# A change to a kernel

A Trainium2 kernel in raw Bass. Each change is traced through the code before it is run; then its result is given, and at the end why.

## The inputs

From the reference program:

~~~python
kernel_name = 'mk_dlrm_tower_d1_rec_r8_99ea77'
~~~

The reference program's inputs, by name, type and shape:

~~~text
r_dense_features: float32 [512, 128]
ids: int32 [512, 26]
tbl_0: float32 [1250, 128]
tbl_1: float32 [12500, 128]
tbl_2: float32 [1000, 128]
tbl_3: float32 [1000, 128]
tbl_4: float32 [1000, 128]
tbl_5: float32 [1250, 128]
tbl_6: float32 [12500, 128]
tbl_7: float32 [125000, 128]
tbl_8: float32 [12500, 128]
tbl_9: float32 [1000, 128]
tbl_10: float32 [1000, 128]
tbl_11: float32 [1250, 128]
tbl_12: float32 [12500, 128]
tbl_13: float32 [12500, 128]
tbl_14: float32 [1250, 128]
tbl_15: float32 [1250, 128]
tbl_16: float32 [1250, 128]
tbl_17: float32 [1000, 128]
tbl_18: float32 [1000, 128]
tbl_19: float32 [1250, 128]
tbl_20: float32 [1000, 128]
tbl_21: float32 [12500, 128]
tbl_22: float32 [1000, 128]
tbl_23: float32 [1250, 128]
tbl_24: float32 [1250, 128]
tbl_25: float32 [1250, 128]
W_top1: float32 [607, 512]
b_top1: float32 [512]
W_top2: float32 [512, 256]
b_top2: float32 [256]
W_top3: float32 [256, 1]
~~~

## The kernel

This version passes the check below.

~~~python
import concourse.bass as bass
from concourse import mybir
from contextlib import ExitStack
P = 128
B, D = 512, 128
TABLES = 26
F = TABLES + 1
TILES = B // P
S, Q = 4, 32
BLOCK = 32
PER_DMA = P // BLOCK
BLOCKS = B // BLOCK
R = P // BLOCK
E = Q // R
ONEHOT = [2, 0, 5, 3, 4, 9, 10, 17, 18, 20, 22]
SHARED = 1
NOH = len(ONEHOT)
ROWS = [1000] + [1250] * 2 + [1000] * 8
GROUPS = [(0,), (1, 2), (3, 4), (5, 6)]
PAIRS_OF_LAST = [(7, 8), (9, 10)]
LAST = PAIRS_OF_LAST[0] + PAIRS_OF_LAST[1]
HALF_B = B // 2
CHUNKS = [8] + [10] * 2 + [8] * 8
LAST_K = [rows - P * (chunks - 1) for rows, chunks in zip(ROWS, CHUNKS)]
MAX_CHUNKS = max(CHUNKS)
EDGE = 96
GROUP_CHUNKS = [CHUNKS[g[0]] for g in GROUPS]
GROUP_START = [sum(GROUP_CHUNKS[:g]) for g in range(len(GROUPS) + 1)]
LAST_CHUNKS = CHUNKS[LAST[0]]
HALF_START = [GROUP_START[-1], GROUP_START[-1] + LAST_CHUNKS]
PIECES = [[(0, 2), (2, 4), (4, 8)]] + [[(0, 5), (5, 10)]] * 2 + [[(0, 8)]] * 8
PIECE_ORDER = [(i, k) for g in GROUPS + PAIRS_OF_LAST for k in range(len(PIECES[g[0]])) for i in g]
OH_BUFS, ID_BUFS = 8, 3
SPREAD = 3
OUT_GROUPS = len(GROUPS)
OUT_TILE = [OUT_GROUPS + 2, OUT_GROUPS + 4, OUT_GROUPS + 5]
RING = 36
RING_AT = []
for chunks in CHUNKS:
    at = RING_AT[-1] + CHUNKS[len(RING_AT) - 1] if RING_AT else 0
    RING_AT.append(at if at + chunks <= RING else 0)
BEFORE = [max((j for j in range(i) if RING_AT[j] < RING_AT[i] + CHUNKS[i] and RING_AT[i] < RING_AT[j] + CHUNKS[j]),
              default=None) for i in range(NOH)]
EDGE_CHUNKS = [RING_AT[i] + CHUNKS[i] - 1 for i in range(NOH)
               if not any(RING_AT[j] <= RING_AT[i] + CHUNKS[i] - 1 < RING_AT[j] + CHUNKS[j] for j in range(i))]
GATHERED = [t for t in range(TABLES) if t not in ONEHOT]
GATHERED.insert(3, ONEHOT[SHARED])
NGA = len(GATHERED)
NWIDE = 4
LOOKUPS = ONEHOT
LAST_SLOT = LAST[0] - 1
IN_SLOTS = ONEHOT[:SHARED] + ONEHOT[SHARED + 1:LAST[0]] + [ONEHOT[pair[j]] for j in range(2) for pair in PAIRS_OF_LAST]
SLOTS = [t + 1 for t in IN_SLOTS] + [0] + [t + 1 for t in GATHERED]
DENSE_SLOT = NOH - 1
DMAS = NGA // PER_DMA - 1
TILE_DMAS = NWIDE + R * DMAS
WIDE_SLOT = DENSE_SLOT + 1
GATHER_SLOT = WIDE_SLOT + NWIDE
SHARED_SLOT = WIDE_SLOT + NWIDE - 1
UNIT_DMAS = [NWIDE, NWIDE, NWIDE - 1, NWIDE - 1]
assert DMAS == NWIDE - 1
ROW_BUFS = 7
FP = 32
G1 = F - 1
PAIRS = F * (F - 1) // 2
PAIR_CHUNKS = 3
PC = PAIRS // PAIR_CHUNKS
H1, H2 = 512, 256
M1, M2 = H1 // P, H2 // P
BANK = 512
PACK = 5
STARTS = range(1, F - 1, PACK)
def rectangle(a):
    return [(f, g) for g in range(a, min(a + PACK, F)) for f in range(a)]
def diagonal(n):
    return [(a + i, a + i + n) for a in STARTS for i in range(PACK - n)]
PACKED = {}
ORDER = []
for part, members in ([(("rectangle", a), rectangle(a)) for a in (*STARTS, F - 1)]
                      + [(("diagonal", n), diagonal(n)) for n in range(1, PACK)]):
    PACKED[part] = len(ORDER)
    ORDER += members
assert len(ORDER) == len(set(ORDER)) == PAIRS
LATE = 14
ACT_CHUNKS = {1: 2, 2: 2, 3: 1}
PACED = 27
UNITS = []
for tile in range(TILES):
    UNITS.append((tile, None, 0, UNIT_DMAS[tile]))
    for r in range(R):
        UNITS.append((tile, r, NWIDE + r * DMAS, DMAS))
tile, r, first, count = UNITS.pop()
UNITS += [(tile, r, first, count - 1), (tile, r, first + count - 1, 1)]
NU = len(UNITS)
def units_for(t, r):
    return NU if (t, r) == (TILES - 1, R - 1) else t * (R + 1) + r + 2
def landed(u):
    return 16 * sum(UNITS[v][3] for v in range(u % ROW_BUFS, u + 1, ROW_BUFS))
def tower(nc, ids_gather, ids_oh, dense, tables, gather_tables, w1_dense, w1_pairs, b1, w2, b2, w3, y):
    f32, f32r, i32 = mybir.dt.float32, mybir.dt.float32r, mybir.dt.int32
    ALU, ACT = mybir.AluOpType, mybir.ActivationFunctionType
    with ExitStack() as ctx:
        def sb(name, shape, dt=f32):
            return ctx.enter_context(nc.sbuf_tensor(name, shape, dt))
        def sem(name):
            return ctx.enter_context(nc.semaphore(name))
        ids_sb = sb("ids_sb", [P, TILES + 1, TILE_DMAS], i32)
        index = sb("index", [P, TILES * TILE_DMAS], i32)
        ids_real = sb("ids_real", [P, B], f32r)
        select = sb("select", [P, SPREAD, P], f32r)
        ids_rep = sb("ids_rep", [P, ID_BUFS, 2, B])
        ids_rows = ids_rep[0:SPREAD, ID_BUFS - 1, 0, :].bitcast(i32)
        dense_sb = sb("dense_sb", [P, TILES, D])
        dense_t = dense_sb.rearrange("d t (s q) -> d t s q", s=S)
        rows = sb("rows", [P, ROW_BUFS, NWIDE, D])
        feat = sb("feat", [P, TILES, Q, S, FP])
        ident = sb("ident", [P, P])
        row_no_i = sb("row_no_i", [P, 2, MAX_CHUNKS], i32)
        row_no = sb("row_no", [P, 2, MAX_CHUNKS])
        minus_row_no = sb("minus_row_no", [P, 2, MAX_CHUNKS])
        raw = sb("raw", [P, RING, D])
        hi = sb("hi", [P, RING, D], f32r)
        lo = sb("lo", [P, RING, D], f32r)
        onehot = sb("onehot", [P, OH_BUFS, 2, B], f32r)
        turned = sb("turned", [P, G1, Q])
        packed = sb("packed", [P, PAIRS])
        pairsT = sb("pairsT", [PC, PAIR_CHUNKS, P])
        w1_dense_sb = sb("w1_dense_sb", [P, 2, H1])
        w1_pairs_sb = sb("w1_pairs_sb", [PC, PAIR_CHUNKS, H1])
        w2_sb = sb("w2_sb", [P, M1, H2])
        w3_sb = sb("w3_sb", [P, M2])
        b1_sb = sb("b1_sb", [P, M1])
        b2_sb = sb("b2_sb", [P, M2])
        h1 = sb("h1", [P, M1, P])
        h2 = sb("h2", [P, M2, P])
        y_sb = ids_rep[0:1, 0, 0, :]
        ps = ctx.enter_context(nc.psum_tensor("ps", [P, 8, BANK], f32))
        ps_unit = [ps[:, 0], ps[:, 1]]
        ps_gram = [ps[:, 6:8], ps[:, 2:4]]
        ps_gram_rows = [banks.rearrange("p k (i f) -> p (k i) f", f=FP) for banks in ps_gram]
        ps_zt = ps[:, 4]
        ps_mlp = ps[:, 5]
        ps_lookup = [ps[:, 2 + 2 * (g % 2):2 + 2 * (g % 2) + len(members)] for g, members in enumerate(GROUPS)]
        ps_last = [[ps[:, 2 + 2 * half + j].rearrange("d (i b) -> d i b", i=2) for j in range(2)] for half in range(2)]
        ps_ids = [ps[:, 6], ps[:, 7], ps[:, 3]]
        ps_dense = ps[:, 6]
        h1_sums = [[(ps_mlp, ps_zt)[m // (M1 // 2)][:, m % (M1 // 2) * P:(m % (M1 // 2) + 1) * P] for m in range(M1)]
                   for t in range(TILES - 1)]
        h1_sums.append([bank[:, 0:P] for bank in (*ps_unit, ps_gram[0][:, 1], ps_gram[0][:, 0])])
        ids_landed, ids_rows_landed, dense_landed = sem("ids_landed"), sem("ids_rows_landed"), sem("dense_landed")
        w1_landed, w23_landed = sem("w1_landed"), sem("w23_landed")
        raw_landed = [[sem(f"raw_landed{i}_{k}") for k in range(len(PIECES[i]))] for i in range(NOH)]
        rows_landed = [sem(f"rows_landed{i}") for i in range(ROW_BUFS)]
        ident_ready, edge_ready = sem("ident_ready"), sem("edge_ready")
        row_no_i_ready, row_no_ready, minus_row_no_ready = (sem("row_no_i_ready"), sem("row_no_ready"),
                                                            sem("minus_row_no_ready"))
        index_ready, dense_weights_ready = sem("index_ready"), sem("dense_weights_ready")
        ids_blank = sem("ids_blank")
        ids_real_ready, select_ready, ids_spread, ids_rep_ready = (sem("ids_real_ready"), sem("select_ready"),
                                                                   sem("ids_spread"), sem("ids_rep_ready"))
        ids_rep_landed = [sem(f"ids_rep_landed{g}") for g in range(len(GROUPS) + len(PAIRS_OF_LAST))]
        hi_ready, lo_ready, onehot_ready, onehot_used = (sem("hi_ready"), sem("lo_ready"), sem("onehot_ready"),
                                                         sem("onehot_used"))
        distance_ready, onehot_a_ready = sem("distance_ready"), sem("onehot_a_ready")
        lookup_out, last_out, pass_done = sem("lookup_out"), sem("last_out"), sem("pass_done")
        dense_done, dense_out = sem("dense_done"), sem("dense_out")
        unit_done, unit_out = sem("unit_done"), sem("unit_out")
        gram_done = sem("gram_done")
        turned_ready, packed_v, packed_a = sem("turned_ready"), sem("packed_v"), sem("packed_a")
        zt_done, zt_out = sem("zt_done"), sem("zt_out")
        h1a_done, h1b_done, h1a_out, h1b_out = sem("h1a_done"), sem("h1b_done"), sem("h1a_out"), sem("h1b_out")
        h2a_done, h2b_done, h2a_out, h2b_out = sem("h2a_done"), sem("h2b_done"), sem("h2a_out"), sem("h2b_out")
        gathers_issued = sem("gathers_issued")
        y_done, y_out, y_stored = sem("y_done"), sem("y_out"), sem("y_stored")
        def slot_of_all_rows(slot, b0, b1):
            return feat[:, :, :, :, slot].rearrange("d t q s -> d (t q s)")[:, b0:b1]
        def slot_pairs(a, b0, b1):
            return feat[:, :, :, :, a:a + 2].rearrange("d t q s i -> d (t q s) i")[:, b0:b1]
        def columns(g):
            return slice(HALF_B if SHARED in GROUPS[g] else 0, len(GROUPS[g]) * B)
        def ids_of(g):
            return ids_rep[:, g % ID_BUFS].rearrange("p i b -> p (i b)")[:, columns(g)]
        def onehot_of(g, j):
            return onehot[:, j % OH_BUFS].rearrange("p i b -> p (i b)")[:, columns(g)]
        def slots_of_last(half, j, b0, b1):
            return slot_pairs(LAST_SLOT + 2 * j, half * HALF_B + b0, half * HALF_B + b1)
        def hi_order(i, k):
            return PIECE_ORDER.index((i, k)) + 1
        def made(g, c):
            starts = GROUP_START[:-1] + HALF_START
            return starts[g] + c + 1 - sum(n for h, n in ACT_CHUNKS.items() if h < g)
        def made_by_act(g, c):
            return sum(n for h, n in ACT_CHUNKS.items() if h <= g) - GROUP_CHUNKS[g] + c + 1
        def all_used(i):
            return GROUP_START[next(g for g, members in enumerate(GROUPS) if i in members) + 1]
        block = ctx.enter_context(nc.Block())
        @block.gpsimd
        def _(pool):
            pool.iota(row_no_i[:, 0, 0:7], pattern=[[1, 7]], base=0, channel_multiplier=7).then_inc(row_no_i_ready, 1)
            pool.iota(row_no_i[:, 0, 7:8], pattern=[[1, 1]], base=7 * P, channel_multiplier=1).then_inc(row_no_i_ready, 1)
            pool.memset(ident[:, :], 0.0).then_inc(ident_ready, 1)
            pool.wait_ge(ident_ready, 1)
            pool.affine_select(out=ident[:, :], in_=ident[:, :], compare_op=ALU.not_equal, fill=1.0, base=0,
                               pattern=[[-1, P]], channel_multiplier=1).then_inc(ident_ready, 1)
            pool.iota(row_no_i[:, 1, 0:9], pattern=[[1, 9]], base=0, channel_multiplier=9).then_inc(row_no_i_ready, 1)
            pool.iota(row_no_i[:, 1, 9:10], pattern=[[1, 1]], base=9 * P, channel_multiplier=1).then_inc(row_no_i_ready, 1)
            pool.wait_ge(index_ready, 1)
            for u, (t, r, first, count) in enumerate(UNITS):
                if u >= ROW_BUFS:
                    pool.wait_ge(unit_done, u - ROW_BUFS + 1)
                for m in range(count):
                    n = t * TILE_DMAS + first + m
                    pool.indirect_dma_start(
                        out=rows[:, u % ROW_BUFS, m, :], out_offset=None, in_=gather_tables,
                        in_offset=bass.IndirectOffsetOnAxis(ap=index[:, n:n + 1], axis=0)
                    ).then_inc(rows_landed[u % ROW_BUFS], 16)
                    if sum(unit[3] for unit in UNITS[:u]) + m < PACED:
                        pool.engine_nop().then_inc(gathers_issued, 1)
        @block.sync
        def _(sp):
            sp.dma_start(ids_sb[:, :, :], ids_gather).then_inc(ids_landed, 16)
            sp.dma_start(ids_rows[:, :], ids_oh[0:SPREAD, :]).then_inc(ids_rows_landed, 16)
            def load_ids(g):
                if g >= ID_BUFS:
                    sp.wait_ge(onehot_ready, made(g - ID_BUFS + 1, -1))
                    if g > ID_BUFS:
                        sp.wait_ge(onehot_a_ready, made_by_act(g - ID_BUFS, GROUP_CHUNKS[g - ID_BUFS] - 1))
                a = (GROUPS + PAIRS_OF_LAST)[g][0]
                sp.dma_start(ids_rep[:, g % ID_BUFS].rearrange("p i b -> p (i b)").bitcast(i32),
                             ids_oh[a:a + 2, :].rearrange("i b -> (i b)").partition_broadcast(P)
                             ).then_inc(ids_rep_landed[g], 16)
            def load_table(i, k):
                a, b = PIECES[i][k]
                n = CHUNKS[i] - 1
                if k == 0 and BEFORE[i] is not None:
                    sp.wait_ge(lo_ready, hi_order(BEFORE[i], len(PIECES[BEFORE[i]]) - 1))
                at = RING_AT[i]
                main = min(b, n)
                sp.dma_start(raw[:, at + a:at + main],
                             tables[LOOKUPS[i]][0:P * n, :].rearrange("(p c) d -> p c d", c=n)[:, a:main]
                             ).then_inc(raw_landed[i][k], 16)
                if b > n:
                    sp.dma_start(raw[0:LAST_K[i], at + n], tables[LOOKUPS[i]][P * n:ROWS[i], :]
                                 ).then_inc(raw_landed[i][k], 16)
            sp.wait_ge(edge_ready, len(EDGE_CHUNKS))
            for k in range(3):
                load_table(0, k)
            for k in range(2):
                load_table(1, k)
                load_table(2, k)
            sp.wait_ge(ids_real_ready, 1)
            load_ids(2)
            load_table(3, 0)
            sp.dma_start(dense_sb[:, :, :], dense.rearrange("(t p) d -> p t d", p=P)).then_inc(dense_landed, 16)
            load_table(4, 0)
            load_ids(3)
            load_table(5, 0)
            load_table(6, 0)
            load_ids(4)
            load_table(7, 0)
            load_table(8, 0)
            load_ids(5)
            load_table(9, 0)
            load_table(10, 0)
            sp.dma_start(w1_dense_sb[:, :, :], w1_dense.rearrange("(k p) n -> p k n", p=P)).then_inc(w1_landed, 16)
            sp.dma_start(w1_pairs_sb[:, :, :], w1_pairs.rearrange("(k p) n -> p k n", p=PC)).then_inc(w1_landed, 16)
            sp.dma_start(b1_sb[:, :], b1).then_inc(w1_landed, 16)
            sp.dma_start(w2_sb[:, :, :], w2.rearrange("(k p) n -> p k n", p=P)).then_inc(w23_landed, 16)
            sp.dma_start(w3_sb[:, :], w3).then_inc(w23_landed, 16)
            sp.dma_start(b2_sb[:, :], b2).then_inc(w23_landed, 16)
            sp.wait_ge(y_out, TILES)
            sp.dma_start(y.rearrange("b o -> o b"), y_sb[:, :]).then_inc(y_stored, 16)
            sp.wait_ge(y_stored, 16)
        @block.scalar
        def _(act):
            def make_select():
                act.wait_ge(ident_ready, 2)
                nc.scalar.activation(select[:, :, :], ident[:, 0:SPREAD].unsqueeze(2).to_broadcast([P, SPREAD, P]),
                                     ACT.Copy).then_inc(select_ready, 1)
            def copy_ids(i):
                act.wait_ge(ids_spread, i + 1)
                nc.scalar.activation(ids_rep[:, (i + 1) // 2, (i + 1) % 2 if i else 0, :], ps_ids[i],
                                     ACT.Copy).then_inc(ids_rep_ready, 1)
            def high_part(i, k=0):
                if k == 0 and BEFORE[i] is not None:
                    act.wait_ge(onehot_used, all_used(BEFORE[i]))
                a, b = PIECES[i][k]
                act.wait_ge(raw_landed[i][k], 32 if b == CHUNKS[i] else 16)
                at = RING_AT[i]
                nc.scalar.activation(hi[:, at + a:at + b], raw[:, at + a:at + b], ACT.Copy).then_inc(hi_ready, 1)
            def lookup_evacuate(g):
                act.wait_ge(onehot_used, GROUP_START[g + 1])
                a = IN_SLOTS.index(ONEHOT[GROUPS[g][-1]]) + 1 - len(GROUPS[g])
                if len(GROUPS[g]) == 1:
                    step = nc.scalar.activation(slot_of_all_rows(a, 0, B), ps_lookup[g][:, 0], ACT.Copy)
                elif SHARED in GROUPS[g]:
                    nc.scalar.activation(slot_of_all_rows(SHARED_SLOT, HALF_B, B), ps_lookup[g][:, 0, HALF_B:B], ACT.Copy)
                    step = nc.scalar.activation(slot_of_all_rows(a + 1, 0, B), ps_lookup[g][:, 1], ACT.Copy)
                else:
                    step = nc.scalar.activation(slot_pairs(a, 0, B), ps_lookup[g].rearrange("d i b -> d b i"), ACT.Copy)
                step.then_inc(lookup_out, 1)
            def act_one_hot(g, c):
                j, kind = GROUP_START[g] + c, 0 if CHUNKS[GROUPS[g][0]] == CHUNKS[0] else 1
                ids, out = ids_of(g), onehot_of(g, j)
                if g >= 2:
                    act.wait_ge(ids_rep_landed[g], 16)
                    ids = ids.bitcast(i32)
                act.wait_ge(onehot_used, j - OH_BUFS + 1)
                nc.scalar.activation(out, ids, ACT.Abs, bias=minus_row_no[:, kind, c:c + 1]).then_inc(distance_ready, 1)
                act.wait_ge(distance_ready, made_by_act(g, c))
                nc.scalar.activation(out, out, ACT.Relu, bias=1.0, scale=-1.0).then_inc(onehot_a_ready, 1)
            def last_evacuate(half, j, b0, b1):
                act.wait_ge(pass_done, half + 1)
                nc.scalar.activation(slots_of_last(half, j, b0, b1),
                                     ps_last[half][j][:, :, b0:b1].rearrange("d i b -> d b i"),
                                     ACT.Copy).then_inc(lookup_out, 1)
            def dense_evacuate():
                act.wait_ge(dense_done, 1)
                nc.scalar.activation(slot_of_all_rows(DENSE_SLOT, 0, B), ps_dense, ACT.Copy).then_inc(dense_out, 1)
                nc.scalar.activation(dense_t[:, :, :, :].rearrange("d t s q -> d t q s"),
                                     ps_dense.rearrange("d (t q s) -> d t q s", t=TILES, s=S), ACT.Copy).then_inc(dense_out, 1)
            def unit_evacuate(u):
                t, r, first, count = UNITS[u]
                act.wait_ge(unit_done, u + 1)
                if r is None:
                    out = feat[:, t, :, :, WIDE_SLOT:WIDE_SLOT + count].rearrange("d q s f -> d (q s) f")
                    step = nc.scalar.activation(out, ps_unit[u % 2][:, 0:count * P].rearrange("d (f b) -> d b f", f=count),
                                                ACT.Copy)
                else:
                    slot = GATHER_SLOT + (first - NWIDE - r * DMAS) * PER_DMA
                    out = (feat[:, t, r * E:(r + 1) * E, :, slot:slot + count * PER_DMA]
                           .rearrange("d e s f -> d (e s) f"))
                    step = nc.scalar.activation(out, ps_unit[u % 2][:, 0:count * P].rearrange("d (f b) -> d b f", b=BLOCK),
                                                ACT.Copy)
                step.then_inc(unit_out, 1)
            def pack_rectangles(starts):
                for a in starts:
                    n = min(PACK, F - a)
                    at = PACKED["rectangle", a]
                    step = nc.scalar.activation(packed[:, at:at + n * a].rearrange("p (g f) -> p g f", f=a),
                                                turned[:, a - 1:a - 1 + n, 0:a], ACT.Copy)
                return step
            def pack_tile(t):
                act.wait_ge(turned_ready, 2 * t + 1)
                if t:
                    act.wait_ge(zt_done, t)
                pack_rectangles([a for a in (*STARTS, F - 1) if a >= LATE])
                act.wait_ge(turned_ready, 2 * t + 2)
                pack_rectangles([a for a in STARTS if a < LATE]).then_inc(packed_a, 1)
            def h1_first_half(t):
                act.wait_ge(h1a_done, t + 1)
                if t == 0:
                    act.wait_ge(w1_landed, 48)
                for m in range(M1 // 2):
                    last = nc.scalar.activation(h1[:, m, :], h1_sums[t][m], ACT.Relu, bias=b1_sb[:, m:m + 1])
                last.then_inc(h1a_out, 1)
            def h2_first_half(t):
                act.wait_ge(h2a_done, t + 1)
                if t == 0:
                    act.wait_ge(w23_landed, 48)
                nc.scalar.activation(h2[:, 0, :], ps_mlp[:, 0:P], ACT.Relu, bias=b2_sb[:, 0:1]).then_inc(h2a_out, 1)
            make_select()
            copy_ids(0)
            high_part(0, 0)
            high_part(0, 1)
            high_part(0, 2)
            copy_ids(1)
            copy_ids(2)
            high_part(1, 0)
            high_part(2, 0)
            high_part(1, 1)
            high_part(2, 1)
            lookup_evacuate(0)
            act.wait_ge(minus_row_no_ready, 1)
            act_one_hot(1, 8)
            high_part(3)
            act_one_hot(1, 9)
            high_part(4)
            unit_evacuate(0)
            unit_evacuate(1)
            high_part(5)
            act_one_hot(2, 6)
            high_part(6)
            act_one_hot(2, 7)
            lookup_evacuate(1)
            unit_evacuate(2)
            high_part(7)
            high_part(8)
            act_one_hot(3, 7)
            lookup_evacuate(2)
            unit_evacuate(3)
            unit_evacuate(4)
            high_part(9)
            high_part(10)
            lookup_evacuate(3)
            dense_evacuate()
            unit_evacuate(5)
            last_evacuate(0, 0, 0, P)
            last_evacuate(0, 1, 0, P)
            unit_evacuate(6)
            last_evacuate(0, 0, P, HALF_B)
            last_evacuate(0, 1, P, HALF_B)
            unit_evacuate(7)
            unit_evacuate(8)
            pack_tile(0)
            unit_evacuate(9)
            last_evacuate(1, 0, 0, HALF_B)
            unit_evacuate(10)
            h1_first_half(0)
            pack_tile(1)
            unit_evacuate(11)
            h2_first_half(0)
            unit_evacuate(12)
            unit_evacuate(13)
            h1_first_half(1)
            unit_evacuate(14)
            h2_first_half(1)
            pack_tile(2)
            unit_evacuate(15)
            unit_evacuate(16)
            h1_first_half(2)
            unit_evacuate(17)
            unit_evacuate(18)
            h2_first_half(2)
            unit_evacuate(19)
            unit_evacuate(20)
            pack_tile(3)
            h1_first_half(3)
            h2_first_half(3)
        @block.vector
        def _(dve):
            def low_part(i, k):
                if k == 0 and BEFORE[i] is not None:
                    dve.wait_ge(onehot_used, all_used(BEFORE[i]))
                dve.wait_ge(hi_ready, hi_order(i, k))
                a, b = RING_AT[i] + PIECES[i][k][0], RING_AT[i] + PIECES[i][k][1]
                nc.vector.tensor_tensor(lo[:, a:b], raw[:, a:b], hi[:, a:b].bitcast(f32),
                                        ALU.subtract).then_inc(lo_ready, 1)
            def one_hots(g, c0, c1):
                ids = ids_of(g)
                if c0 == 0 and g < 2:
                    dve.wait_ge(ids_rep_ready, (1, SPREAD)[g])
                elif c0 == 0:
                    dve.wait_ge(ids_rep_landed[g], 16)
                if g >= 2:
                    ids = ids.bitcast(i32)
                kind = 0 if CHUNKS[GROUPS[g][0]] == CHUNKS[0] else 1
                for c in range(c0, c1):
                    j = GROUP_START[g] + c
                    if j >= OH_BUFS:
                        dve.wait_ge(onehot_used, j - OH_BUFS + 1)
                    nc.vector.tensor_scalar(onehot_of(g, j), ids, row_no[:, kind, c:c + 1], None,
                                            ALU.is_equal).then_inc(onehot_ready, 1)
            def last_one_hots(half, c0, c1):
                if half == 0 and c0 == 0:
                    dve.wait_ge(ids_rep_landed[len(GROUPS)], 16)
                    dve.wait_ge(ids_rep_landed[len(GROUPS) + 1], 16)
                first = len(GROUPS) % ID_BUFS
                ids = ids_rep[:, first:first + 2].rearrange("p g i b -> p (g i) b").bitcast(i32)
                for c in range(c0, c1):
                    j = HALF_START[half] + c
                    if half == 1 and c == LAST_CHUNKS - 1:
                        dve.wait_ge(pass_done, 1)
                    else:
                        dve.wait_ge(onehot_used, j - OH_BUFS + 1)
                    nc.vector.tensor_scalar(onehot[:, j % OH_BUFS].rearrange("p i (k b) -> p (i k) b", k=2),
                                            ids[:, :, half * HALF_B:(half + 1) * HALF_B], row_no[:, 0, c:c + 1], None,
                                            ALU.is_equal).then_inc(onehot_ready, 1)
            def last_evacuate():
                dve.wait_ge(pass_done, 2)
                nc.vector.tensor_copy(slots_of_last(1, 1, 0, HALF_B),
                                      ps_last[1][1].rearrange("d i b -> d b i")).then_inc(last_out, 1)
            def turn(t):
                dve.wait_ge(gram_done, (t + 1) * R)
                if t:
                    dve.wait_ge(packed_a, t)
                    dve.wait_ge(packed_v, t)
                for a, b in ((LATE, F), (1, LATE)):
                    nc.vector.transpose(turned[:, a - 1:b - 1, :], ps_gram_rows[t % 2][:, :, a - 1:b - 1]
                                        .rearrange("p q g -> p g q")).then_inc(turned_ready, 1)
            def pack_diagonals(t):
                dve.wait_ge(turned_ready, 2 * t + 2)
                if t:
                    dve.wait_ge(zt_done, t)
                for n in range(1, PACK):
                    at, k = PACKED["diagonal", n], PACK - n
                    last = nc.vector.tensor_copy(
                        packed[:, at:at + k * len(STARTS)].rearrange("p (k i) -> p k i", i=k),
                        bass.AP(tensor=turned, offset=n * Q + 1,
                                ap=[[G1 * Q, P], [PACK * (Q + 1), len(STARTS)], [Q + 1, k]]))
                last.then_inc(packed_v, 1)
            def zt_evacuate(t):
                dve.wait_ge(zt_done, t + 1)
                for a, b in ((0, 1), (1, PAIR_CHUNKS)):
                    nc.vector.tensor_copy(pairsT[:, a:b, :], ps_zt[0:PC, a * P:b * P]
                                          .rearrange("p (c b) -> p c b", b=P)).then_inc(zt_out, 1)
            def h1_second_half(t):
                for m in range(M1 // 2, M1):
                    dve.wait_ge(h1b_done, t + 1 + (m - M1 // 2 if t == TILES - 1 else 0))
                    nc.vector.tensor_scalar(h1[:, m, :], h1_sums[t][m], b1_sb[:, m:m + 1], 0.0,
                                            ALU.add, ALU.max).then_inc(h1b_out, 1)
            def let_gathers_in(n):
                dve.wait_ge(gathers_issued, n)
            def h2_second_half(t):
                dve.wait_ge(h2b_done, t + 1)
                if t == 0:
                    dve.wait_ge(w23_landed, 48)
                nc.vector.tensor_scalar(h2[:, 1, :], ps_zt[:, 0:P], b2_sb[:, 1:2], 0.0,
                                        ALU.add, ALU.max).then_inc(h2b_out, 1)
            def y_evacuate(t):
                dve.wait_ge(y_done, t + 1)
                nc.vector.tensor_copy(y_sb[0:1, t * P:(t + 1) * P].rearrange("o (q s) -> o s q", s=S),
                                      ps_mlp[0:1, 0:P].rearrange("o (s q) -> o s q", s=S)).then_inc(y_out, 1)
            for at in EDGE_CHUNKS:
                nc.vector.memset(raw[EDGE:P, at, :], 0.0).then_inc(edge_ready, 1)
            nc.vector.memset(ids_real[:, :].bitcast(f32), 0.0).then_inc(ids_blank, 1)
            dve.wait_ge(row_no_i_ready, 4)
            nc.vector.tensor_copy(row_no[:, 0, 0:8], row_no_i[:, 0, 0:8]).then_inc(row_no_ready, 1)
            nc.vector.tensor_copy(row_no[:, 1, :], row_no_i[:, 1, :]).then_inc(row_no_ready, 1)
            dve.wait_ge(ids_landed, 16)
            nc.vector.tensor_tensor(index[:, :].rearrange("p (t m) -> p t m", m=TILE_DMAS), ids_sb[:, 0:TILES, :],
                                    ids_sb[:, TILES:TILES + 1, :].to_broadcast([P, TILES, TILE_DMAS]),
                                    ALU.add).then_inc(index_ready, 1)
            dve.wait_ge(ids_rows_landed, 16)
            dve.wait_ge(ids_blank, 1)
            nc.vector.tensor_copy(ids_real[0:SPREAD, :], ids_rows[:, :]).then_inc(ids_real_ready, 1)
            dve.wait_ge(row_no_ready, 2)
            for kind, chunks in enumerate((CHUNKS[0], MAX_CHUNKS)):
                last = nc.vector.tensor_scalar(minus_row_no[:, kind, 0:chunks], row_no[:, kind, 0:chunks], -1.0, None,
                                               ALU.mult)
            last.then_inc(minus_row_no_ready, 1)
            one_hots(0, 0, 2)
            low_part(0, 0)
            let_gathers_in(1)
            one_hots(0, 2, 4)
            low_part(0, 1)
            let_gathers_in(2)
            one_hots(0, 4, 6)
            low_part(0, 2)
            let_gathers_in(3)
            one_hots(0, 6, 8)
            let_gathers_in(4)
            one_hots(1, 0, 1)
            low_part(1, 0)
            let_gathers_in(5)
            low_part(2, 0)
            one_hots(1, 1, 2)
            let_gathers_in(6)
            one_hots(1, 2, 4)
            let_gathers_in(7)
            one_hots(1, 4, 5)
            low_part(1, 1)
            let_gathers_in(8)
            low_part(2, 1)
            one_hots(1, 5, 6)
            let_gathers_in(9)
            one_hots(1, 6, 8)
            let_gathers_in(10)
            low_part(3, 0)
            let_gathers_in(11)
            one_hots(2, 0, 1)
            low_part(4, 0)
            let_gathers_in(12)
            one_hots(2, 1, 3)
            let_gathers_in(13)
            one_hots(2, 3, 5)
            let_gathers_in(14)
            one_hots(2, 5, 6)
            low_part(5, 0)
            let_gathers_in(15)
            low_part(6, 0)
            let_gathers_in(16)
            one_hots(3, 0, 2)
            let_gathers_in(17)
            one_hots(3, 2, 4)
            let_gathers_in(18)
            one_hots(3, 4, 6)
            let_gathers_in(19)
            one_hots(3, 6, 7)
            low_part(7, 0)
            let_gathers_in(20)
            low_part(8, 0)
            let_gathers_in(21)
            last_one_hots(0, 0, 2)
            let_gathers_in(22)
            last_one_hots(0, 2, 4)
            let_gathers_in(23)
            last_one_hots(0, 4, 6)
            let_gathers_in(24)
            last_one_hots(0, 6, 7)
            low_part(9, 0)
            let_gathers_in(25)
            last_one_hots(0, 7, 8)
            low_part(10, 0)
            let_gathers_in(27)
            last_one_hots(1, 0, 8)
            dve.wait_ge(w1_landed, 48)
            nc.vector.tensor_tensor(w1_dense_sb[:, 0, :], w1_dense_sb[:, 0, :], w1_dense_sb[:, 1, :],
                                    ALU.add).then_inc(dense_weights_ready, 1)
            turn(0)
            pack_diagonals(0)
            last_evacuate()
            zt_evacuate(0)
            turn(1)
            pack_diagonals(1)
            h1_second_half(0)
            h2_second_half(0)
            y_evacuate(0)
            zt_evacuate(1)
            h1_second_half(1)
            turn(2)
            pack_diagonals(2)
            h2_second_half(1)
            y_evacuate(1)
            zt_evacuate(2)
            h1_second_half(2)
            h2_second_half(2)
            turn(3)
            pack_diagonals(3)
            zt_evacuate(3)
            y_evacuate(2)
            h1_second_half(3)
            h2_second_half(3)
            y_evacuate(3)
        @block.tensor
        def _(pe):
            def spread_ids(i):
                nc.tensor.matmul(ps_ids[i], select[:, i, :], ids_real[:, :], start=True, stop=True).then_inc(ids_spread, 1)
            def one_hots_of(g, c):
                if g in ACT_CHUNKS and c >= GROUP_CHUNKS[g] - ACT_CHUNKS[g]:
                    pe.wait_ge(onehot_a_ready, made_by_act(g, c))
                else:
                    pe.wait_ge(onehot_ready, made(g, c))
            def lookup(g, c0, c1):
                if c0 == 0 and g >= 2:
                    pe.wait_ge(lookup_out, g - 1)
                for c in range(c0, c1):
                    one_hots_of(g, c)
                    for j, i in enumerate(GROUPS[g]):
                        k = LAST_K[i] if c == CHUNKS[i] - 1 else P
                        piece = next((n for n, (a, b) in enumerate(PIECES[i]) if a == c), None)
                        b = slice(HALF_B if i == SHARED else 0, B)
                        matrix, out = onehot[0:k, (GROUP_START[g] + c) % OH_BUFS, j, b], ps_lookup[g][:, j, b]
                        if piece is not None:
                            pe.wait_ge(hi_ready, hi_order(i, piece))
                        nc.tensor.matmul(out, hi[0:k, RING_AT[i] + c], matrix, start=(c == 0), stop=False)
                        if piece is not None:
                            pe.wait_ge(lo_ready, hi_order(i, piece))
                        last = nc.tensor.matmul(out, lo[0:k, RING_AT[i] + c], matrix,
                                                start=False, stop=(c == CHUNKS[i] - 1))
                    last.then_inc(onehot_used, 1)
            def last_lookup(half, k, c0, c1):
                if k == 0 and c0 == 0:
                    pe.wait_ge(lookup_out, OUT_GROUPS - 1 + half)
                for c in range(c0, c1):
                    if k == 0:
                        one_hots_of(len(GROUPS) + half, c)
                    matrices = onehot[:, (HALF_START[half] + c) % OH_BUFS].rearrange("p i (k b) -> p (i k) b", k=2)
                    for j, i in enumerate(PAIRS_OF_LAST[k]):
                        rows_of = LAST_K[i] if c == LAST_CHUNKS - 1 else P
                        matrix = matrices[0:rows_of, 2 * k + j]
                        if half == 0 and c == 0:
                            pe.wait_ge(hi_ready, hi_order(i, 0))
                        nc.tensor.matmul(ps_last[half][j][:, k], hi[0:rows_of, RING_AT[i] + c], matrix,
                                         start=(c == 0), stop=False)
                        if half == 0 and c == 0:
                            pe.wait_ge(lo_ready, hi_order(i, 0))
                        last = nc.tensor.matmul(ps_last[half][j][:, k], lo[0:rows_of, RING_AT[i] + c], matrix,
                                                start=False, stop=(c == LAST_CHUNKS - 1))
                    if k == 1:
                        last.then_inc(pass_done if c == LAST_CHUNKS - 1 else onehot_used, 1)
            def dense_transpose():
                pe.wait_ge(dense_landed, 16)
                pe.wait_ge(ids_rep_ready, 1)
                for t in range(TILES):
                    last = nc.tensor.transpose(ps_dense[:, t * P:(t + 1) * P], dense_sb[:, t, :], ident[:, :])
                last.then_inc(dense_done, 1)
            def unit_transpose(u):
                count = UNITS[u][3]
                if u >= 2:
                    pe.wait_ge(unit_out, u - 1)
                pe.wait_ge(rows_landed[u % ROW_BUFS], landed(u))
                for m in range(count):
                    last = nc.tensor.transpose(ps_unit[u % 2][:, m * P:(m + 1) * P], rows[:, u % ROW_BUFS, m, :], ident[:, :])
                last.then_inc(unit_done, 1)
            def gram_products(t, r):
                pe.wait_ge(unit_out, units_for(t, r))
                if t >= 2:
                    pe.wait_ge(turned_ready, 2 * (t - 1))
                for q in range(r * E, (r + 1) * E):
                    for s in range(S):
                        last = nc.tensor.matmul(ps_gram_rows[t % 2][s * Q:s * Q + G1, q, 0:G1], feat[:, t, q, s, 0:G1],
                                                feat[:, t, q, s, 1:F], start=True, stop=True)
                last.then_inc(gram_done, 1)
            def zt_transpose(t):
                pe.wait_ge(packed_v, t + 1)
                pe.wait_ge(packed_a, t + 1)
                if t == 0:
                    pe.wait_ge(lookup_out, OUT_TILE[2])
                else:
                    pe.wait_ge(h2b_out, t)
                for c in range(PAIR_CHUNKS):
                    last = nc.tensor.transpose(ps_zt[0:PC, c * P:(c + 1) * P], packed[:, c * PC:(c + 1) * PC],
                                               ident[:, :])
                last.then_inc(zt_done, 1)
            def layer1_dense(t, m):
                nc.tensor.matmul(h1_sums[t][m], w1_dense_sb[:, 0, m * P:(m + 1) * P],
                                 dense_t[:, t, :, :].rearrange("d s q -> d (s q)"), start=True, stop=False)
            def layer1_pairs(t, m):
                for c in range(PAIR_CHUNKS):
                    if m == 0 and c < 2:
                        pe.wait_ge(zt_out, 2 * t + c + 1)
                    last = nc.tensor.matmul(h1_sums[t][m], w1_pairs_sb[:, c, m * P:(m + 1) * P], pairsT[:, c, :],
                                            start=False, stop=(c == PAIR_CHUNKS - 1))
                return last
            def layer1_first_half(t):
                if t == 0:
                    pe.wait_ge(last_out, 1)
                    pe.wait_ge(dense_weights_ready, 1)
                    pe.wait_ge(w1_landed, 48)
                else:
                    pe.wait_ge(y_out, t)
                for m in range(M1 // 2):
                    layer1_dense(t, m)
                    last = layer1_pairs(t, m)
                last.then_inc(h1a_done, 1)
            def layer1_second_half(t):
                for m in range(M1 // 2, M1):
                    if m == M1 // 2:
                        pe.wait_ge(zt_out, 2 * t + 2)
                    layer1_dense(t, m)
                    last = layer1_pairs(t, m)
                last.then_inc(h1b_done, 1)
            def last_layer1_dense(units):
                pe.wait_ge(unit_out, NU)
                pe.wait_ge(turned_ready, 2 * (TILES - 1))
                for m in units:
                    layer1_dense(TILES - 1, m)
            def last_layer1_pairs():
                for m in range(M1):
                    last = layer1_pairs(TILES - 1, m)
                    if m >= M1 // 2:
                        last.then_inc(h1b_done, 1)
                    elif m == M1 // 2 - 1:
                        last.then_inc(h1a_done, 1)
            def layer2(t, m0=0, m1=M2):
                if t == 0:
                    pe.wait_ge(w23_landed, 48)
                if m0 == 0:
                    pe.wait_ge(h1a_out, t + 1)
                    if t == TILES - 1:
                        pe.wait_ge(y_out, t)
                for m in range(m0, m1):
                    for c in range(M1):
                        if m == 0 and c >= M1 // 2:
                            pe.wait_ge(h1b_out, t * M1 // 2 + c - M1 // 2 + 1)
                        last = nc.tensor.matmul((ps_mlp, ps_zt)[m][:, 0:P], w2_sb[:, c, m * P:(m + 1) * P],
                                                h1[:, c, :], start=(c == 0), stop=(c == M1 - 1))
                    last.then_inc((h2a_done, h2b_done)[m], 1)
            def layer3(t):
                for c in range(M2):
                    pe.wait_ge((h2a_out, h2b_out)[c], t + 1)
                    last = nc.tensor.matmul(ps_mlp[0:1, 0:P], w3_sb[:, c:c + 1], h2[:, c, :],
                                            start=(c == 0), stop=(c == M2 - 1))
                last.then_inc(y_done, 1)
            def warm_up(n):
                for k in range(n):
                    nc.tensor.matmul(ps[:, 2, 0:P], ident[:, :], ident[:, :], start=True, stop=True)
            pe.wait_ge(ident_ready, 2)
            warm_up(3)
            pe.wait_ge(ids_real_ready, 1)
            pe.wait_ge(select_ready, 1)
            for i in range(SPREAD):
                spread_ids(i)
            warm_up(2)
            lookup(0, 0, 8)
            lookup(1, 0, 5)
            unit_transpose(0)
            lookup(1, 5, 10)
            unit_transpose(1)
            lookup(2, 0, 8)
            unit_transpose(2)
            lookup(3, 0, 4)
            dense_transpose()
            unit_transpose(3)
            lookup(3, 4, 8)
            unit_transpose(4)
            last_lookup(0, 0, 0, 8)
            unit_transpose(5)
            last_lookup(0, 1, 0, 8)
            unit_transpose(6)
            last_lookup(1, 0, 0, 2)
            pe.wait_ge(dense_out, 2)
            pe.wait_ge(lookup_out, OUT_TILE[0])
            gram_products(0, 0)
            gram_products(0, 1)
            last_lookup(1, 0, 2, 6)
            gram_products(0, 2)
            gram_products(0, 3)
            last_lookup(1, 0, 6, 8)
            unit_transpose(7)
            last_lookup(1, 1, 0, 2)
            pe.wait_ge(lookup_out, OUT_TILE[1])
            unit_transpose(8)
            last_lookup(1, 1, 2, 4)
            gram_products(1, 0)
            gram_products(1, 1)
            last_lookup(1, 1, 4, 6)
            unit_transpose(9)
            last_lookup(1, 1, 6, 8)
            unit_transpose(10)
            gram_products(1, 2)
            gram_products(1, 3)
            zt_transpose(0)
            layer1_first_half(0)
            layer1_second_half(0)
            unit_transpose(11)
            layer2(0)
            gram_products(2, 0)
            unit_transpose(12)
            layer3(0)
            zt_transpose(1)
            gram_products(2, 1)
            unit_transpose(13)
            layer1_first_half(1)
            layer1_second_half(1)
            unit_transpose(14)
            gram_products(2, 2)
            layer2(1, 0, 1)
            gram_products(2, 3)
            layer2(1, 1, 2)
            layer3(1)
            unit_transpose(15)
            zt_transpose(2)
            unit_transpose(16)
            layer1_first_half(2)
            unit_transpose(17)
            gram_products(3, 0)
            layer1_second_half(2)
            unit_transpose(18)
            gram_products(3, 1)
            layer2(2, 0, 1)
            unit_transpose(19)
            unit_transpose(20)
            gram_products(3, 2)
            layer2(2, 1, 2)
            gram_products(3, 3)
            last_layer1_dense(range(M1))
            zt_transpose(3)
            layer3(2)
            last_layer1_pairs()
            layer2(3)
            layer3(3)
def kernel(**inputs):
    import numpy as _np
    import concourse.bacc as _bacc
    from concourse import mybir as _mybir
    from concourse.bass_utils import run_bass_kernel_spmd as _run
    nc = _bacc.Bacc("TRN2", target_bir_lowering=False, num_devices=1)
    ids = _np.asarray(inputs["ids"])
    w1 = _np.asarray(inputs["W_top1"])
    reference_pair = {}
    for f in range(F):
        for g in range(f + 1, F):
            reference_pair[f, g] = len(reference_pair)
    order = [D + reference_pair[min(SLOTS[f], SLOTS[g]), max(SLOTS[f], SLOTS[g])] for f, g in ORDER]
    by_tile = ids[:, GATHERED].reshape(TILES, P, NGA)
    wide = by_tile[:, :, :NWIDE].transpose(1, 0, 2)
    blocks = (by_tile[:, :, NWIDE:].reshape(TILES, R, BLOCK, DMAS, PER_DMA).transpose(4, 2, 0, 1, 3)
              .reshape(P, TILES, R * DMAS))
    starts = _np.cumsum([0] + [inputs[f"tbl_{i}"].shape[0] for i in GATHERED[:-1]]).astype(_np.int32)
    starts_wide = _np.tile(starts[:NWIDE], (P, 1))
    starts_blocks = _np.tile(_np.repeat(starts[NWIDE:].reshape(DMAS, PER_DMA).T, BLOCK, axis=0), (1, R))
    laid = {
        "ids_gather": _np.concatenate([
            _np.concatenate([wide, blocks], axis=2),
            _np.concatenate([starts_wide, starts_blocks], axis=1)[:, None, :]], axis=1),
        "gather_tables": _np.concatenate([_np.asarray(inputs[f"tbl_{i}"]) for i in GATHERED], axis=0),
        "ids_oh": ids[:, LOOKUPS].T,
        "dense": inputs["r_dense_features"],
        **{f"tbl_{i}": inputs[f"tbl_{i}"] for i in LOOKUPS},
        "w1_dense": _np.concatenate([w1[0:D], w1[D + PAIRS:]], axis=0),
        "w1_pairs": w1[order],
        "b1": _np.asarray(inputs["b_top1"]).reshape(M1, P).T,
        "w2": inputs["W_top2"],
        "b2": _np.asarray(inputs["b_top2"]).reshape(M2, P).T,
        "w3": _np.asarray(inputs["W_top3"]).reshape(M2, P).T,
    }
    arrays, args = {}, {}
    for name, a in laid.items():
        a = _np.ascontiguousarray(a)
        arrays[f"in_{name}"] = a
        args[name] = nc.dram_tensor(f"in_{name}", a.shape, _mybir.dt.from_np(a.dtype), kind="ExternalInput").ap()
    args["tables"] = {i: args.pop(f"tbl_{i}") for i in LOOKUPS}
    out = nc.dram_tensor("y", (B, 1), _mybir.dt.float32, kind="ExternalOutput").ap()
    tower(nc, y=out, **args)
    r = _run(nc, [arrays], core_ids=[0])
    return r.results[0]["y"]
~~~

## The check

Each version is built for the chip and then run in the instruction-level simulator with its race detector on. The run must end, and the outputs must be finite and agree with the reference within bounds. A version can fail by a data race, a semaphore race, a deadlock, NaN or inf, wrong values, a read of memory that it has not written, or a refusal by the build. The simulator fills memory that was never written with NaN and refuses most reads of bytes that still belong to an earlier tile.

## Change 1, to the kernel above

~~~diff
--- before.py
+++ after.py
@@ -28,7 +28,7 @@
 GROUP_START = [sum(GROUP_CHUNKS[:g]) for g in range(len(GROUPS) + 1)]
 LAST_CHUNKS = CHUNKS[LAST[0]]
 HALF_START = [GROUP_START[-1], GROUP_START[-1] + LAST_CHUNKS]
-PIECES = [[(0, 2), (2, 4), (4, 8)]] + [[(0, 5), (5, 10)]] * 2 + [[(0, 8)]] * 8
+PIECES = [[(0, 2), (2, 4), (4, 8)]] + [[(0, 2), (2, 6), (6, 10)]] * 2 + [[(0, 8)]] * 8
 PIECE_ORDER = [(i, k) for g in GROUPS + PAIRS_OF_LAST for k in range(len(PIECES[g[0]])) for i in g]
 OH_BUFS, ID_BUFS = 8, 3
 SPREAD = 3
@@ -82,7 +82,7 @@
     ORDER += members
 assert len(ORDER) == len(set(ORDER)) == PAIRS
 LATE = 14
-ACT_CHUNKS = {1: 2, 2: 2, 3: 1}
+ACT_CHUNKS = {0: 1, 1: 2, 2: 2, 3: 1}
 PACED = 27
 UNITS = []
 for tile in range(TILES):
@@ -219,11 +219,10 @@
         @block.sync
         def _(sp):
             sp.dma_start(ids_sb[:, :, :], ids_gather).then_inc(ids_landed, 16)
-            sp.dma_start(ids_rows[:, :], ids_oh[0:SPREAD, :]).then_inc(ids_rows_landed, 16)
             def load_ids(g):
                 if g >= ID_BUFS:
                     sp.wait_ge(onehot_ready, made(g - ID_BUFS + 1, -1))
-                    if g > ID_BUFS:
+                    if g - ID_BUFS in ACT_CHUNKS:
                         sp.wait_ge(onehot_a_ready, made_by_act(g - ID_BUFS, GROUP_CHUNKS[g - ID_BUFS] - 1))
                 a = (GROUPS + PAIRS_OF_LAST)[g][0]
                 sp.dma_start(ids_rep[:, g % ID_BUFS].rearrange("p i b -> p (i b)").bitcast(i32),
@@ -245,7 +244,7 @@
             sp.wait_ge(edge_ready, len(EDGE_CHUNKS))
             for k in range(3):
                 load_table(0, k)
-            for k in range(2):
+            for k in range(3):
                 load_table(1, k)
                 load_table(2, k)
             sp.wait_ge(ids_real_ready, 1)
@@ -305,7 +304,8 @@
                 if g >= 2:
                     act.wait_ge(ids_rep_landed[g], 16)
                     ids = ids.bitcast(i32)
-                act.wait_ge(onehot_used, j - OH_BUFS + 1)
+                if j >= OH_BUFS:
+                    act.wait_ge(onehot_used, j - OH_BUFS + 1)
                 nc.scalar.activation(out, ids, ACT.Abs, bias=minus_row_no[:, kind, c:c + 1]).then_inc(distance_ready, 1)
                 act.wait_ge(distance_ready, made_by_act(g, c))
                 nc.scalar.activation(out, out, ACT.Relu, bias=1.0, scale=-1.0).then_inc(onehot_a_ready, 1)
@@ -359,6 +359,7 @@
                 if t == 0:
                     act.wait_ge(w23_landed, 48)
                 nc.scalar.activation(h2[:, 0, :], ps_mlp[:, 0:P], ACT.Relu, bias=b2_sb[:, 0:1]).then_inc(h2a_out, 1)
+            nc.scalar.dma_start(ids_rows[:, :], ids_oh[0:SPREAD, :]).then_inc(ids_rows_landed, 16)
             make_select()
             copy_ids(0)
             high_part(0, 0)
@@ -368,10 +369,13 @@
             copy_ids(2)
             high_part(1, 0)
             high_part(2, 0)
+            act.wait_ge(minus_row_no_ready, 1)
+            act_one_hot(0, 7)
             high_part(1, 1)
             high_part(2, 1)
+            high_part(1, 2)
+            high_part(2, 2)
             lookup_evacuate(0)
-            act.wait_ge(minus_row_no_ready, 1)
             act_one_hot(1, 8)
             high_part(3)
             act_one_hot(1, 9)
@@ -538,22 +542,24 @@
             one_hots(0, 4, 6)
             low_part(0, 2)
             let_gathers_in(3)
-            one_hots(0, 6, 8)
+            one_hots(0, 6, 7)
             let_gathers_in(4)
+            low_part(1, 0)
             one_hots(1, 0, 1)
-            low_part(1, 0)
+            low_part(2, 0)
             let_gathers_in(5)
-            low_part(2, 0)
             one_hots(1, 1, 2)
+            low_part(1, 1)
             let_gathers_in(6)
+            low_part(2, 1)
             one_hots(1, 2, 4)
-            let_gathers_in(7)
+            let_gathers_in(8)
             one_hots(1, 4, 5)
-            low_part(1, 1)
-            let_gathers_in(8)
-            low_part(2, 1)
+            low_part(1, 2)
+            let_gathers_in(9)
+            low_part(2, 2)
             one_hots(1, 5, 6)
-            let_gathers_in(9)
+            let_gathers_in(10)
             one_hots(1, 6, 8)
             let_gathers_in(10)
             low_part(3, 0)
~~~

### Trace

1. Hunks in order.
 - `PIECES`: tables 1 and 2 go to pieces (0,2),(2,6),(6,10). This touches `PIECE_ORDER`, `hi_order`, `raw_landed`.
 - `ACT_CHUNKS` gains `0: 1`. This touches `made`, `made_by_act`, `one_hots_of`.
 - The `ids_rows` DMA leaves the sync queue, and `load_ids` tests `g - ID_BUFS in ACT_CHUNKS`.
 - The loading loop for tables 1 and 2 runs `range(3)`.
 - `act_one_hot` waits on `onehot_used` only when `j >= OH_BUFS`.
 - Scalar issues the `ids_rows` DMA first.
 - Scalar runs `act_one_hot(0, 7)` after `high_part(2, 0)`, with the `minus_row_no_ready` wait moved up, plus `high_part(1, 2)` and `(2, 2)`.
 - Vector makes chunks 0..6 of group 0, and the group 1 order and pacing change.

2. Pieces. `PIECE_ORDER` becomes (0,0),(0,1),(0,2),(1,0),(2,0),(1,1),(2,1),(1,2),(2,2),(3,0),(4,0), and so on. Scalar issues `high_part` in exactly that order, and Vector issues `low_part` likewise. `hi_order(1,0)=4`, `hi_order(2,2)=9`, `hi_order(3,0)=10` therefore match the counts. For piece (6,10), n=9 and main=9, so one DMA loads chunks 6..8 and a second loads the edge. That is 32 increments, as `32 if b == CHUNKS[i] else 16` expects. Pieces (0,2) and (2,6) give 16 each. On the Tensor side, piece starts at c=0, 2, 6 trigger waits on both `hi_ready` and `lo_ready`.

3. Ring. `RING_AT` is 0, 8, 18, 28, 0, ... and does not depend on the pieces. `BEFORE[1]` and `BEFORE[2]` are None, and `BEFORE[4]` uses `len(PIECES[...]) - 1`, which follows any change of piece count. Nothing moves.

4. Counts. `GROUP_START` is 0, 8, 18, 26, 34.
 - Vector now makes 7, 8, 6, 7 chunks, 28 in all before the last halves.
 - `made(0,6)=7`; `made(1,0)=8+1-1=8`; `made(2,0)=19-3=16` against 7+8+1=16; `made(4,0)=35-6=29`; `made(5,0)=43-6=37`. All agree.
 - `made_by_act(0,7)=1-8+8=1`; group 1 gives 2 and 3; group 2 gives 4 and 5; group 3 gives 6. Scalar issues in that order, and `distance_ready` matches.
 - PE takes chunk 7 of group 0 through `onehot_a_ready >= 1`.

5. Reuse of `ids_rep`. `load_ids(3)` overwrites buffer 0 after `onehot_ready >= made(1,-1)=7` and, since 0 is in `ACT_CHUNKS`, `onehot_a_ready >= 1`. The Relu that gives 1 starts after the Abs read the ids. `load_ids(4)` waits for 15 and 3, `load_ids(5)` for 21 and 5. Closed.

6. `ids_rows` DMA on the scalar queue: plain int32 copy, legal for HWDGE. `ids_rows` is a view of `ids_rep[0:3, 2, 0]`. Vector waits `ids_rows_landed, 16` before the copy, and `load_ids(2)` waits `ids_real_ready`. No access is left open.

7. Could the new order deadlock?
 - `act_one_hot(0, 7)` needs `minus_row_no_ready`, incremented by Vector before any `hi_ready` wait. Vector's way there needs `ids_rows_landed`, whose DMA heads the scalar stream.
 - Vector's c=7 of group 1 has j=15 and waits `onehot_used >= 8`. PE reaches that with Scalar's chunk 7, issued earlier.
 - `low_part(1,1)` waits hi 6; Scalar does `high_part(1,1)` directly after the one-hot.
 - Pacing waits stay at 10 or below here, and Pool issues 23 gathers before its first `unit_done` wait.
 No cycle.

8. Operands of the new `act_one_hot(0, 7)`. j=7, slot 7, first use, so skipping the `onehot_used` wait leaves no earlier reader or writer. `kind` is 0, and the bias is `minus_row_no[:, 0, 7:8]`, written by the first of two Vector ops whose second one carries the increment. Does that increment cover the first op? Vector is strict FIFO, and the kernel relies on `last.then_inc` elsewhere for groups of ops. This leans on completion order within Vector and is not the weak point.

9. The ids operand: `ids = ids_of(g)` is `ids_rep[:, 0]` columns 0..511. Its writer is `copy_ids(0)`, a Scalar activation with `.then_inc(ids_rep_ready, 1)`. Which wait on Scalar covers that completion before the Abs? The `g >= 2` wait does not apply. Waits after `copy_ids(0)`, in order:
 - `raw_landed[0][0..2]`: sync DMAs behind `edge_ready`, independent of `ids_rep`.
 - `ids_spread >= 2` and `>= 3`: PE matmuls, behind `ident_ready`, `ids_real_ready`, `select_ready`. None follows from `ids_rep_ready`.
 - `raw_landed[1][0]`, `raw_landed[2][0]`: again sync DMAs. The sync stream reads no `ids_rep_ready`.
 - `minus_row_no_ready >= 1`: incremented by Vector before `one_hots(0, 0, 2)`, hence before Vector waits `ids_rep_ready`.
 So no semaphore chain runs from the completion of `copy_ids(0)` to the Abs read.

10. How was the old first use ordered? `act_one_hot(1, 8)` reads buffer 1, written by `copy_ids(1)` and `copy_ids(2)`. It waits `onehot_used >= 9`. PE gives 9 only after `onehot_ready` for chunk 0 of group 1, which Vector makes after `ids_rep_ready >= 3`. That chain closed it. For group 0 the guard `if j >= OH_BUFS` removes even the `onehot_used` wait, and `lookup_evacuate(0)` now comes after the use.

11. Does Scalar program order suffice? The page "VectorE: DVE Perf Modes" in the Trainium skill says a same-engine read-after-write is not safe without a semaphore, naming a ScalarE case too; it also says one intervening Vector op removes the measured effect. Seven Scalar activations sit between `copy_ids(0)` and the Abs, so silicon would probably deliver right values. The check, however, looks for an ordering. The kernel pays for it in similar spots: `dve.wait_ge(ids_blank, 1)` and `dve.wait_ge(row_no_ready, 2)` each guard a same-engine dependency with ops in between, and `distance_ready` guards Abs to Relu. The new read has no counterpart.

12. Remaining places: Vector's `one_hots(1, 0, 1)` still waits `ids_rep_ready >= 3`; `raw_landed` gains only two semaphores; SBUF is unchanged. These hold.

13. Weighing. Counts, ring reuse and progress all hold, and values would be right. The single open access is Scalar's Abs over `ids_rep[:, 0, 0]` against Scalar's own `copy_ids(0)` write, ordered by program order alone on every schedule. The forecast is a data race report on `ids_rep`; the doubt is whether the detector accepts the intervening instructions as ordering.

Verdict before the run: it fails with a data race (chance of passing: 32 in 100).

### Result

The version failed with a data race.

~~~text
RaceCondition: Single-core race (core 0)
READ(ids_rep) without proper synchronization with prior op WRITE(ids_rep) which is Activation instruction #3, but this READ is only synchronized with Activation instructions through #2.
Prior Instruction I-355 : ACT Activation wait:S[ids_spread]>=1 out=[dt.float32@ids_rep_set:[[3072, 128], [1, 512]]] in=[dt.float32@ps_set+3072:[[4096, 128], [1, 512]], 0, 1, 0] func=ActivationFunctionType.Copy  update:S[ids_rep_ready]++1
Current Instruction I-371 : ACT Activation wait:S[minus_row_no_ready]>=1 out=[dt.float32r@onehot_set+7168:[[8192, 128], [1, 512]]] in=[dt.float32@ids_rep_set:[[3072, 128], [1, 512]], dt.float32@minus_row_no_set+7:[[20, 128], [1, 1]], 1, 0] func=ActivationFunctionType.Abs  update:S[distance_ready]++1
~~~

## Trying a fix

Steps 9 to 11 found it. I-355 is `copy_ids(0)`, Activation instruction #3; I-371 is the Abs of `act_one_hot(0, 7)`, slot offset 7168, synchronized only through #2. The helper must wait on `ids_rep_ready`; waiting there also makes group 1's indirect ordering explicit.

~~~diff
--- before.py
+++ after.py
@@ -302,4 +302,6 @@
                 j, kind = GROUP_START[g] + c, 0 if CHUNKS[GROUPS[g][0]] == CHUNKS[0] else 1
                 ids, out = ids_of(g), onehot_of(g, j)
+                if g < 2:
+                    act.wait_ge(ids_rep_ready, (1, SPREAD)[g])
                 if g >= 2:
                     act.wait_ge(ids_rep_landed[g], 16)
~~~

The completion of `copy_ids(0)` now gates the Abs. All three `copy_ids` calls precede both guarded uses on Scalar and need nothing from them, so the waits for 1 and 3 cannot deadlock. Later increments follow the counted ones in Scalar's queue, as Vector's existing waits already require. No count or buffer changes. The remaining risk is a second fault hidden by the first report, in the new piece order or pacing; the trace's counts speak against it. Chance of passing: 91 in 100.

The patched version passed the check.

The run confirms that the wait on `ids_rep_ready` ends the report; the patched version was not run on a chip. It cures the fault and keeps the whole change. For group 1 the wait for 3 repeats an order that `onehot_used` already gave. "both guarded uses" is off: three calls are guarded, `act_one_hot(0, 7)`, `act_one_hot(1, 8)` and `act_one_hot(1, 9)`. No run tested the group 1 wait alone.

## Why change 1 failed

Program order between compute instructions on Scalar or Vector does not by itself order a read after a write in the check: the message shows it for this Scalar pair, and the Trainium skill's Vector page likewise warns that a same-engine read-after-write is not safe there. Before the change Vector made all of group 0's one-hots, behind its own wait for `ids_rep_ready` at 1.

Chip harm is unclear: seven activations separate the pair, and the skill gives one intervening op as removing the stale read for Vector ops only.

The trace in hindsight. Step 9 decided it by listing the Scalar waits after `copy_ids(0)` and finding none that leads back to `ids_rep_ready`; step 10 named what protected the older use. A recount agrees: seven activations in between, `made(2,0)=16`, `made(4,0)=29`, `made(5,0)=37`, 23 gathers before Pool's first `unit_done` wait. Step 13 left in doubt whether intervening instructions count as ordering; the message settles that the checker does not accept them. The patched version leaves the counts, ring and pacing of steps 2 to 7 as they were, and the check raises nothing against them.

To carry over. When a helper that makes one-hots on Scalar is called for an earlier group, list the semaphore waits between Scalar's own write of the ids and the new read, and find one that can pass only after that write has completed. An order that a later chunk gets through `onehot_used` is absent for a chunk in the first round of slots, where that wait would ask for 0 or less, and program order does not replace it in the check.
